# A change to a kernel

A Trainium2 kernel in raw Bass. Each change is traced through the code before it is run; then its result is given, and at the end why.

## The inputs

The reference program's inputs, by name, type and shape:

~~~text
x: float32 [8, 128, 512]
ctx_4096: float32 [8, 128, 512]
mask_BxSxS2_bk0: bool [8, 128, 128]
g_xattn: float32 [1]
g_ffn: float32 [1]
L0_xattn_position_bias: float32 [32, 128, 128]
L0_xattn_ln_weight: float32 [512]
L0_xattn_w_q: float32 [4096, 512]
L0_xattn_w_k: float32 [4096, 512]
L0_xattn_w_v: float32 [4096, 512]
L0_xattn_w_out: float32 [512, 4096]
L0_ffn_W_base: float32 [512, 512]
L0_ffn_b_base: float32 [512]
L0_ffn_W_gate: float32 [8, 512]
L0_ffn_A: float32 [8, 16, 512]
L0_ffn_B: float32 [8, 512, 16]
~~~

## The kernel

This version passes the check below. Parts that the changes do not touch are left out, as marked.

~~~python
from contextlib import ExitStack
import concourse.bass as bass
from concourse import mybir
ALU = mybir.AluOpType
ACT = mybir.ActivationFunctionType
F32 = mybir.dt.float32
F32R = mybir.dt.float32r
U8 = mybir.dt.uint8
U32 = mybir.dt.uint32
AX_X = mybir.AxisListType.X
P = 128
B = 8
D = 512
C = D // P
H = 32
GH = 4
G = H // GH
T = B * P
HALF = B // 2
E = 8
R = 16
ER = E * R
AG = ER + E
EPS = 1e-5
MASKED = -1e30
Q = 32
LAST = H - 1
BEFORE_LATE = 4 * (H - 4)
BANK = 512
def split_before(h):
    return 4 * h + 4 - (1 if isinstance(h, int) and h == H - 1 else 2 if isinstance(h, int) and h == H else 0)
def split_k(h):
    if isinstance(h, int) and h < 2:
        return 1 + 2 * h
    return split_before(h - 2) + 3
def stage_count(n, parity):
    fewer = 16 if isinstance(n, int) and n >= H - 2 else 0
    return 32 * n + (64 if parity == 0 else 32) - fewer
def bias_count(h, parity):
    return 8 * h + (16 if parity == 0 else 8)
def program(nc, x, ctx, mask, gates, bias, ln_w, w_q, w_k, w_v, w_o, w_base, b_base, w_ag, w_b, out):
    with ExitStack() as stack:
        def sb(name, shape, dt=F32):
            return stack.enter_context(nc.sbuf_tensor(name, shape, dt))
        def pb(name):
            return stack.enter_context(nc.psum_tensor(name, [P, BANK], F32))
        def sem(name):
            return stack.enter_context(nc.semaphore(name))
        xT_hi, xT_lo = sb("xT_hi", [P, C, T], F32R), sb("xT_lo", [P, C, T], F32R)
        ctxT_hi, ctxT_lo = sb("ctxT_hi", [P, C, T], F32R), sb("ctxT_lo", [P, C, T], F32R)
        acc = sb("acc", [P, B, D])
        wq_hi, wq_lo = sb("wq_hi", [P, 2, C, P], F32R), sb("wq_lo", [P, 2, C, P], F32R)
        wk_hi, wk_lo = sb("wk_hi", [P, 2, C, P], F32R), sb("wk_lo", [P, 2, C, P], F32R)
        wv_hi, wv_lo = sb("wv_hi", [P, C, GH * P], F32R), sb("wv_lo", [P, C, GH * P], F32R)
        wo_hi, wo_lo = sb("wo_hi", [P, 2, D], F32R), sb("wo_lo", [P, 2, D], F32R)
        ag_hi, ag_lo = sb("ag_hi", [P, C, AG], F32R), sb("ag_lo", [P, C, AG], F32R)
        stage = sb("stage", [P, 2, 4, D])
        qT, kT = sb("qT", [P, T]), sb("kT", [P, T])
        v = sb("v", [P, B, GH * P])
        probs, probsT = sb("probs", [P, B, P]), sb("probsT", [P, B, P])
        attn_hi, attn_lo = sb("attn_hi", [P, 2, T], F32R), sb("attn_lo", [P, 2, T], F32R)
        pos_bias = sb("pos_bias", [P, 2, P])
        mask8 = sb("mask8", [P, B, P], U8)
        mask_bias, full_bias = sb("mask_bias", [P, B, P]), sb("full_bias", [P, B, P])
        row_any, row_scale = sb("row_any", [P, B]), sb("row_scale", [P, B])
        neg_max, sums, sums_inv, prob_scale = (sb(n, [P, B]) for n in ("neg_max", "sums", "sums_inv", "prob_scale"))
        ident = sb("ident", [P, P])
        ln_w_sb = sb("ln_w_sb", [P, C])
        gates_sb, gates_tanh = sb("gates_sb", [P, 2]), sb("gates_tanh", [P, 2])
# ... lines 70 to 75 left out
        var_eps, rstd, rms_in, rms_inv, x_scale = (
            sb(n, [P, B]) for n in ("var_eps", "rstd", "rms_in", "rms_inv", "x_scale"))
        logits, top8, top_i = sb("logits", [P, 2, E]), sb("top8", [P, 2, 8]), sb("top_i", [P, 2, 8], U32)
        top_f = sb("top_f", [P, 2, 2])
        gap, ratio, ratio1, w_first, w_second = (
            sb(n, [P, 2]) for n in ("gap", "ratio", "ratio1", "w_first", "w_second"))
        route1, route2, route = (sb(n, [P, 2, E]) for n in ("route1", "route2", "route"))
        hw = sb("hw", [P, 2, ER])
        hwT_hi, hwT_lo = sb("hwT_hi", [P, 2, P], F32R), sb("hwT_lo", [P, 2, P], F32R)
        y_norm = [stage[:, t // HALF, t % HALF, :] for t in range(B)]
        wb_hi = wq_hi[:, 0, :, :].rearrange("p c n -> p (c n)")
        wb_lo = wq_lo[:, 0, :, :].rearrange("p c n -> p (c n)")
        ag_raw = stage[:, 0, 2:4, :].rearrange("p a n -> p (a n)")[:, 0:C * AG]
        x_norm = [buf[:, HALF * i:HALF * (i + 1), :] for buf in (full_bias, probs, probsT) for i in range(2)]
        x_norm += [qT[:, i * BANK:(i + 1) * BANK].rearrange("p (c n) -> p c n", c=C) for i in range(2)]
        ctx_raw = [v[:, b, :].rearrange("p (c t) -> p c t", c=C) for b in range(B)]
        proj = [pb("proj0"), pb("proj1")]
        score = [pb("score0"), pb("score1")]
        turned = [pb("turned0"), pb("turned1")]
        attended = [pb("attended0"), pb("attended1")]
        x_bank = turned + attended
        stage_loaded = [sem("stage_loaded0"), sem("stage_loaded1")]
        bias_loaded = [sem("bias_loaded0"), sem("bias_loaded1")]
# ... lines 99 to 124 left out
        y_made, y_turned, y_hi_made, y_lo_made = (
            sem(n) for n in ("y_made", "y_turned", "y_hi_made", "y_lo_made"))
        ag_projected, base_projected = sem("ag_projected"), sem("base_projected")
        experts_found, route_chain, route_made = sem("experts_found"), sem("route_chain"), sem("route_made")
        gap_made, ratio_made, hw_made, hw_turned = (
            sem(n) for n in ("gap_made", "ratio_made", "hw_made", "hw_turned"))
        hw_hi_made, hw_lo_made, delta_added = sem("hw_hi_made"), sem("hw_lo_made"), sem("delta_added")
        x1_shifted, out_made = sem("x1_shifted"), sem("out_made")
        def run_steps(eng, step):
            for h in range(GH):
                step(h, h % GH)
            with eng.Fori(1, G - 1) as g:
                for j in range(GH):
                    step(g * GH + j, j)
            for h in range(H - GH, H):
                step(h, h % GH)
        def turned_by_pe(h):
            return isinstance(h, int) and h in (0, LAST)
        def is_last(h):
            return isinstance(h, int) and h == LAST
        def is_first(h):
            return isinstance(h, int) and h == 0
        def in_last_pair(h):
            return isinstance(h, int) and h >= H - 2
        def wo_place(h, p):
            if in_last_pair(h):
                return tuple(w[:, p, :, :].rearrange("p c n -> p (c n)") for w in (wk_hi, wk_lo))
            return wo_hi[:, p, :], wo_lo[:, p, :]
        def attn_place(h, p):
            if in_last_pair(h):
                return ctxT_hi[:, p, :], ctxT_lo[:, p, :]
            return attn_hi[:, p, :], attn_lo[:, p, :]
        def pieces(h, j):
            raw = [stage[:, j % 2, i, :] for i in range(4)]
            four = [r.rearrange("p (c n) -> p c n", c=C) for r in raw]
            p = j % 2
            found = [wo_place(h, p) + (raw[0],), (wv_hi[:, j, :], wv_lo[:, j, :], raw[1])]
            if not isinstance(h, int) or h + 2 <= LAST:
                found += [(wk_hi[:, p, :, :], wk_lo[:, p, :, :], four[2]),
                          (wq_hi[:, p, :, :], wq_lo[:, p, :, :], four[3])]
            elif h == LAST - 1:
                found.append((ag_hi[:, :, :], ag_lo[:, :, :], ag_raw.rearrange("p (c n) -> p c n", c=C)))
            else:
                found.append((wb_hi, wb_lo, raw[2]))
            return found
        first_v = [(wv_hi[:, c, :], wv_lo[:, c, :], stage[:, 1, c, :]) for c in range(C)]
        first_qk = []
        for i in range(2):
            for k, (hi, lo) in enumerate(((wk_hi, wk_lo), (wq_hi, wq_lo))):
                raw = stage[:, 0, 2 * i + k, :].rearrange("p (c n) -> p c n", c=C)
                first_qk.append((hi[:, i, :, :], lo[:, i, :, :], raw))
        block = stack.enter_context(nc.Block())
        @block.sync
        def _(sp):
            def load_first(c, tiles):
                sp.dma_start(stage[:, 1, c, :], w_v[c, :, :]).then_inc(first_v_loaded[c], 16)
                for b in tiles:
                    sp.dma_start(v[:, b, :], ctx[:, b, :]).then_inc(ctx_loaded[b], 16)
            load_first(0, [0])
            load_first(1, [])
            load_first(2, [])
            load_first(3, [1, 2, 3])
            sp.dma_start(mask8[:, :, :], mask).then_inc(small_loaded, 16)
            sp.dma_start(ln_w_sb[:, :], ln_w).then_inc(small_loaded, 16)
            sp.dma_start(gates_sb[:, :], gates.partition_broadcast(P)).then_inc(small_loaded, 16)
            sp.dma_start(b_base_sb[:, :], b_base.partition_broadcast(P)).then_inc(small_loaded, 16)
            def load_x(i):
                sp.dma_start(acc[:, HALF * i:HALF * (i + 1), :],
                             x[HALF * i:HALF * (i + 1), :, :].rearrange("b p d -> p b d")).then_inc(x_loaded[i], 16)
            load_x(0)
            for b in range(4, B):
                sp.dma_start(v[:, b, :], ctx[:, b, :]).then_inc(ctx_loaded[b], 16)
            for i in range(2):
                sp.dma_start(stage[:, 0, 2 * i, :], w_k[i, :, :]).then_inc(first_qk_loaded[2 * i], 16)
                sp.dma_start(stage[:, 0, 2 * i + 1, :], w_q[i, :, :]).then_inc(first_qk_loaded[2 * i + 1], 16)
                if i == 0:
                    load_x(1)
            for i in range(2):
                sp.dma_start(pos_bias[:, i, :], bias[i, :, :]).then_inc(bias_loaded[i], 16)
            def step(n, j):
                p = j % 2
                if isinstance(n, int) and n == 1:
                    sp.wait_ge(first_v_lo_made, C)
                else:
                    sp.wait_ge(lo_made, 4 if isinstance(n, int) and n == 0 else split_before(n - 1))
                sp.dma_start(stage[:, p, 0, :], w_o[n, :, :]).then_inc(stage_loaded[p], 16)
                wide = w_base[j, :, :] if isinstance(n, int) and n >= H - GH else w_v[n + GH, :, :]
                sp.dma_start(stage[:, p, 1, :], wide).then_inc(stage_loaded[p], 16)
                if not isinstance(n, int) or n + 2 <= LAST:
                    sp.dma_start(stage[:, p, 2, :], w_k[n + 2, :, :]).then_inc(stage_loaded[p], 16)
                    sp.dma_start(stage[:, p, 3, :], w_q[n + 2, :, :]).then_inc(stage_loaded[p], 16)
                elif n == LAST - 1:
                    sp.dma_start(ag_raw, w_ag).then_inc(stage_loaded[p], 16)
                else:
                    sp.dma_start(stage[:, p, 2, :], w_b).then_inc(stage_loaded[p], 16)
                if not isinstance(n, int) or n + 2 <= LAST:
                    sp.wait_ge(bias_made, n + 1)
                    sp.dma_start(pos_bias[:, p, :], bias[n + 2, :, :]).then_inc(bias_loaded[p], 16)
            run_steps(sp, step)
            for t in range(B):
                sp.wait_ge(out_made, t + 1)
                sp.dma_start(out[t, :, :], acc[:, t, :]).then_inc(out_stored, 16)
            sp.wait_ge(out_stored, 16 * B)
        @block.gpsimd
        def _(pool):
            pool.memset(ident[:, :], 0.0).then_inc(ident_made, 1)
            pool.memset(half_neg[:, :], -0.5).then_inc(consts_made, 1)
            pool.memset(minus_one[:, :], -1.0).then_inc(consts_made, 1)
            for e in range(E):
                pool.memset(experts[:, e:e + 1], float(e)).then_inc(consts_made, 1)
            pool.wait_ge(ident_made, 1)
            pool.affine_select(out=ident[:, :], in_=ident[:, :], compare_op=ALU.not_equal, fill=1.0,
                               base=0, pattern=[[-1, P]], channel_multiplier=1).then_inc(ident_made, 1)
            pool.wait_ge(consts_made, 2 + E)
            def make_lo(piece, n):
                hi, lo, raw = piece
                pool.wait_ge(hi_made, n)
                pool.tensor_tensor(lo, raw, hi.bitcast(F32), ALU.subtract).then_inc(lo_made, 1)
# ... lines 243 to 250 left out
            def add_bias(h, j):
                p = j % 2
                pool.wait_ge(bias_loaded[p], bias_count(h, p))
                if is_first(h):
                    pool.wait_ge(mask_made, 1)
                    pool.wait_ge(x_turned, 2)
                else:
                    pool.wait_ge(scores_biased, 2 * h)
                pool.tensor_tensor(full_bias[:, :, :], mask_bias[:, :, :],
                                   pos_bias[:, p, :].unsqueeze(1).broadcast_to([P, B, P]),
                                   ALU.add).then_inc(bias_made, 1)
            add_bias(0, 0)
            def scale_probs(h):
                for half in range(2):
                    a, b = HALF * half, HALF * (half + 1)
                    pool.wait_ge(scale_made, 2 * h + half + 1)
                    pool.tensor_tensor(probs[:, a:b, :], probs[:, a:b, :],
                                       prob_scale[:, a:b].unsqueeze(2).broadcast_to([P, HALF, P]),
                                       ALU.mult).then_inc(probs_scaled, 1)
            def step(h, j):
                for i, piece in enumerate(pieces(h, j)):
                    make_lo(piece, split_before(h) + 1 + i)
                if not is_last(h):
                    scale_probs(h + 1)
                if not isinstance(h, int) or h + 2 <= LAST:
                    add_bias(h + 2, j)
# ... lines 277 to 315 left out
        def _(act):
            def make_hi(piece):
                hi, _, raw = piece
                act.activation(hi, raw, ACT.Copy).then_inc(hi_made, 1)
            def copy_v(g, t):
                act.wait_ge(v_projected, B * g + t + 1)
                if not (isinstance(g, int) and g == 0):
                    act.wait_ge(attn_made, 2 * (GH * g - 1) + t // HALF + 1)
                act.activation(v[:, t, :], proj[t % 2][:, :], ACT.Copy).then_inc(v_copied, 1)
            def first_v_hi(c):
                act.wait_ge(first_v_loaded[c], 16)
                act.activation(first_v[c][0], first_v[c][2], ACT.Copy).then_inc(first_v_hi_made, 1)
            def ctx_hi(b):
                act.wait_ge(ctx_loaded[b], 16)
                act.activation(ctxT_hi[:, :, b * P:(b + 1) * P], ctx_raw[b], ACT.Copy).then_inc(ctx_hi_made, 1)
            def x_hi(b):
                act.wait_ge(x_turned, b + 1)
                for c in range(C):
                    ins = act.activation(xT_hi[:, c, b * P:(b + 1) * P], x_bank[b % 4][:, c * P:(c + 1) * P],
                                         ACT.Identity, scale=ln_w_sb[:, c:c + 1])
                ins.then_inc(x_hi_made, 1)
            def copy_kq(h, k, half):
                act.wait_ge(qk_projected, 4 * h + 2 * k + half + 1)
                if not is_first(h):
                    act.wait_ge(scores_made, 2 * (h - 1) + half + 1)
                act.activation((kT, qT)[k][:, half * BANK:(half + 1) * BANK], proj[half][:, :],
                               ACT.Copy).then_inc(qk_copied, 1)
            first_v_hi(0)
            ctx_hi(0)
            for c in range(1, C):
                first_v_hi(c)
            def first_qk_hi(i):
                act.wait_ge(first_qk_loaded[i], 16)
                make_hi(first_qk[i])
# ... lines 350 to 376 left out
            def exp_scores(h, half):
                act.wait_ge(max_made, 2 * h + half + 1)
                for b in range(HALF * half, HALF * (half + 1)):
                    ins = act.activation(probs[:, b, :], probs[:, b, :], ACT.Exp, bias=neg_max[:, b:b + 1],
                                         scale=1.0, accum_out=sums[:, b:b + 1])
                ins.then_inc(exp_made, 1)
            def step(h, j):
# ... lines 384 to 397 left out
                if not is_last(h):
                    copy_kq(h + 1, 1, 0)
                    copy_kq(h + 1, 1, 1)
                for half in range(2 if turned_by_pe(h) else 0):
                    act.wait_ge(probs_turned, 2 * h + half + 1)
                    if not is_first(h):
                        act.wait_ge(attn_made, 2 * (h - 1) + half + 1)
                    act.activation(probsT[:, HALF * half:HALF * (half + 1), :], turned[half][:, :],
                                   ACT.Copy).then_inc(probsT_copied, 1)
                for half in range(2):
                    act.wait_ge(attn_made, 2 * h + half + 1)
                    if j % 2 == 0 and half == 0 and not is_first(h) and not in_last_pair(h):
                        act.wait_ge(out_projected, 4 * h)
                    act.activation(attn_place(h, j % 2)[0][:, half * BANK:(half + 1) * BANK], attended[half][:, :],
                                   ACT.Copy).then_inc(attn_hi_made, 1)
                    if not is_last(h):
                        exp_scores(h + 1, half)
                if j == GH - 1 and not is_last(h):
                    for t in range(B):
                        copy_v_next(h, t)
            def copy_v_next(h, t):
                act.wait_ge(v_projected, 2 * (h + 1) + t + 1)
                act.wait_ge(attn_made, 2 * h + t // HALF + 1)
                act.activation(v[:, t, :], proj[t % 2][:, :], ACT.Copy).then_inc(v_copied, 1)
            copy_kq(0, 1, 0)
            copy_kq(0, 1, 1)
            exp_scores(0, 0)
            exp_scores(0, 1)
            run_steps(act, step)
            def make_y(t):
                act.wait_ge(f_pow, 2 * t + 2)
                act.activation(y_norm[t], acc[:, t, :], ACT.Identity, bias=y_shift[:, t:t + 1],
                               scale=rstd[:, t:t + 1]).then_inc(y_made, 1)
            def y_hi(t):
                act.wait_ge(y_turned, t + 1)
                act.activation(xT_hi[:, :, t * P:(t + 1) * P],
                               attended[t % 2][:, :].rearrange("p (c t) -> p c t", c=C),
                               ACT.Copy).then_inc(y_hi_made, 1)
            def hw_hi(t):
                act.wait_ge(hw_turned, t + 1)
                if t >= 2:
                    act.wait_ge(delta_added, t - 1)
                act.activation(hwT_hi[:, t % 2, :], turned[t % 2][:, 2 * P:3 * P], ACT.Copy).then_inc(hw_hi_made, 1)
            def find_ratio(t):
                act.wait_ge(gap_made, t + 1)
                act.activation(ratio[:, t % 2:t % 2 + 1], gap[:, t % 2:t % 2 + 1], ACT.Exp).then_inc(ratio_made, 1)
            act.wait_ge(lo_made, split_before(H))
            make_y(0)
            make_y(1)
            y_hi(0)
            for t in range(B + 1):
                if t + 1 < B:
                    y_hi(t + 1)
                if t >= 1:
                    hw_hi(t - 1)
                if t < B:
                    find_ratio(t)
                if t + 2 < B:
                    make_y(t + 2)
        @block.vector
        def _(dve):
            def first_v_lo(c):
                hi, lo, raw = first_v[c]
                dve.wait_ge(first_v_hi_made, c + 1)
                dve.tensor_tensor(lo, raw, hi.bitcast(F32), ALU.subtract).then_inc(first_v_lo_made, 1)
            def ctx_lo(b):
                dve.wait_ge(ctx_hi_made, b + 1)
                at = slice(b * P, (b + 1) * P)
                dve.tensor_tensor(ctxT_lo[:, :, at], ctx_raw[b], ctxT_hi[:, :, at].bitcast(F32),
                                  ALU.subtract).then_inc(ctx_lo_made, 1)
            def norm_x(half, meanwhile):
                a, b = HALF * half, HALF * (half + 1)
                dve.wait_ge(x_loaded[half], 16)
                for t in range(a, b):
                    dve.bn_stats(stats[:, t, :], acc[:, t, :]).then_inc(f_chain, 1)
                dve.wait_ge(f_chain, 2 * b - HALF)
                for t in range(a, b):
                    dve.bn_aggr(moments[:, t, :], stats[:, t, :]).then_inc(f_chain, 1)
                dve.wait_ge(f_chain, 2 * b)
                mean, var = moments[:, a:b, 0], moments[:, a:b, 1]
                dve.tensor_scalar(var_eps[:, a:b], var, EPS, None, ALU.add).then_inc(ln_chain, 1)
                meanwhile[0]()
                dve.wait_ge(ln_pow, 2 * half + 1)
                dve.tensor_tensor(rms_in[:, a:b], var, rstd[:, a:b], ALU.mult).then_inc(ln_chain, 1)
                dve.wait_ge(ln_chain, 4 * half + 2)
                dve.tensor_tensor(rms_in[:, a:b], rms_in[:, a:b], rstd[:, a:b], ALU.mult).then_inc(ln_chain, 1)
                dve.wait_ge(ln_chain, 4 * half + 3)
                dve.tensor_scalar(rms_in[:, a:b], rms_in[:, a:b], EPS, None, ALU.add).then_inc(ln_chain, 1)
                meanwhile[1]()
                dve.wait_ge(ln_pow, 2 * half + 2)
                dve.tensor_tensor(x_scale[:, a:b], rstd[:, a:b], rms_inv[:, a:b], ALU.mult).then_inc(mask_chain, 1)
                dve.wait_ge(mask_chain, half + 1)
                for t in range(a, b):
                    dve.tensor_scalar(x_norm[t], acc[:, t, :].rearrange("p (c n) -> p c n", c=C),
                                      moments[:, t, 0:1], x_scale[:, t:t + 1],
                                      ALU.subtract, ALU.mult).then_inc(x_normed, 1)
            def begin_sums():
                dve.wait_ge(x_normed, B)
                dve.tensor_scalar(x_factor[:, :], rstd[:, :], gates_tanh[:, 0:1], None, ALU.mult).then_inc(h_made, 1)
                dve.wait_ge(h_made, 1)
                dve.tensor_tensor(x_shift[:, :], moments[:, :, 0], x_factor[:, :], ALU.mult).then_inc(h_made, 1)
                dve.wait_ge(h_made, 2)
                dve.tensor_scalar(x_factor[:, :], x_factor[:, :], 1.0, None, ALU.add).then_inc(h_made, 1)
                dve.wait_ge(h_made, 3)
                for t in range(B):
                    dve.tensor_scalar(acc[:, t, :], acc[:, t, :], x_factor[:, t:t + 1], x_shift[:, t:t + 1],
                                      ALU.mult, ALU.subtract).then_inc(h_made, 1)
            def x_lo(t):
                dve.wait_ge(x_hi_made, t + 1)
                for c in range(C):
                    at = slice(t * P, (t + 1) * P)
                    ins = dve.scalar_tensor_tensor(out=xT_lo[:, c, at], in0=x_bank[t % 4][:, c * P:(c + 1) * P],
                                                   scalar=ln_w_sb[:, c:c + 1], in1=xT_hi[:, c, at].bitcast(F32),
                                                   op0=ALU.mult, op1=ALU.subtract)
                ins.then_inc(x_lo_made, 1)
# ... lines 513 to 528 left out
            def add_scores_bias(h, half):
                a, b = HALF * half, HALF * (half + 1)
                dve.wait_ge(scores_made, 2 * h + half + 1)
                dve.wait_ge(bias_made, h + 1)
                if not is_first(h):
                    dve.wait_ge(probs_turned, 2 * (h - 1) + half + 1)
                dve.tensor_tensor(probs[:, a:b, :], score[half][:, :].rearrange("p (b k) -> p b k", b=HALF),
                                  full_bias[:, a:b, :], ALU.add).then_inc(scores_biased, 1)
            def take_max(h, half):
                a, b = HALF * half, HALF * (half + 1)
                dve.wait_ge(scores_biased, 2 * h + half + 1)
                dve.tensor_reduce(neg_max[:, a:b], probs[:, a:b, :], AX_X, ALU.max, negate=True).then_inc(max_made, 1)
            def prob_scales(h, half):
                a, b = HALF * half, HALF * (half + 1)
                dve.wait_ge(exp_made, 2 * h + half + 1)
                dve.reciprocal(sums_inv[:, a:b], sums[:, a:b]).then_inc(sums_inverted, 1)
                dve.wait_ge(sums_inverted, 2 * h + half + 1)
                dve.tensor_tensor(prob_scale[:, a:b], sums_inv[:, a:b], row_scale[:, a:b], ALU.mult).then_inc(scale_made, 1)
            def turn_probs(h):
                for half in range(2):
                    a, b = HALF * half, HALF * (half + 1)
                    dve.wait_ge(probs_scaled, 2 * h + half + 1)
                    dve.wait_ge(attn_made, 2 * (h - 1) + half + 1)
                    for rows in range(0, P, Q):
                        for cols in range(0, P, Q):
                            ins = dve.transpose(probsT[cols:cols + Q, a:b, rows:rows + Q],
                                                probs[rows:rows + Q, a:b, cols:cols + Q])
                    ins.then_inc(probs_turned, 1)
            def attn_rest(h, j, half):
                dve.wait_ge(attn_hi_made, 2 * h + half + 1)
                at = slice(half * BANK, (half + 1) * BANK)
                hi, lo = attn_place(h, j % 2)
                dve.tensor_tensor(lo[:, at], attended[half][:, :], hi[:, at].bitcast(F32),
                                  ALU.subtract).then_inc(attn_lo_made, 1)
            def add_out(n, t):
                dve.wait_ge(out_projected, n + 1)
                dve.tensor_tensor(acc[:, t, :], proj[t % 2][:, :], acc[:, t, :], ALU.add).then_inc(out_added, 1)
            def step(h, j):
# ... lines 567 to 574 left out
                if is_last(h):
                    add_out(BEFORE_LATE + B - 1, B - 1)
                    return
                n = None
                if isinstance(h, int) and h == LAST - 1:
                    n = BEFORE_LATE
                elif j % 2 == 1 and not (isinstance(h, int) and h == LAST - 2):
                    n = 4 * (h - 1)
                if n is None or j == GH - 1:
# ... lines 584 to 586 left out
                if n is not None:
                    if isinstance(h, int) and h == 1:
                        dve.wait_ge(h_made, 3 + B)
                    else:
                        dve.wait_ge(out_added, n)
                    for t in range(B - 1 if isinstance(h, int) and h == LAST - 1 else B):
                        add_out(n + t, t)
                        if t in (1, 3) and j != GH - 1:
                            prob_scales(h + 1, t // 2)
                    if j != GH - 1 and not turned_by_pe(h + 1):
                        turn_probs(h + 1)
            add_scores_bias(0, 0)
            take_max(0, 0)
            add_scores_bias(0, 1)
            take_max(0, 1)
            prob_scales(0, 0)
            prob_scales(0, 1)
            begin_sums()
            run_steps(dve, step)
            def make_x1(t):
                dve.wait_ge(out_projected, BEFORE_LATE + B + t + 1)
                if t == 0:
                    dve.wait_ge(out_added, BEFORE_LATE + B)
                dve.tensor_tensor(acc[:, t, :], score[t % 2][:, :], acc[:, t, :], ALU.add).then_inc(x1_made, 1)
                dve.wait_ge(x1_made, t + 1)
                n = 2 * B + 2 * t
                dve.bn_stats(stats[:, t, :], acc[:, t, :]).then_inc(f_chain, 1)
                dve.wait_ge(f_chain, n + 1)
                dve.bn_aggr(moments[:, t, :], stats[:, t, :]).then_inc(f_chain, 1)
                dve.wait_ge(f_chain, n + 2)
                dve.tensor_scalar(var_eps[:, t:t + 1], moments[:, t, 1:2], EPS, None, ALU.add).then_inc(f_var, 1)
            def y_lo(t):
                dve.wait_ge(y_hi_made, t + 1)
                at = slice(t * P, (t + 1) * P)
                dve.tensor_tensor(xT_lo[:, :, at], attended[t % 2][:, :].rearrange("p (c t) -> p c t", c=C),
                                  xT_hi[:, :, at].bitcast(F32), ALU.subtract).then_inc(y_lo_made, 1)
            route_steps = [0]
            def after(ins):
                route_steps[0] += 1
                ins.then_inc(ln_chain, 1)
                dve.wait_ge(ln_chain, 2 * 4 + route_steps[0])
            def find_experts(t):
                p = t % 2
                one = slice(p, p + 1)
                dve.wait_ge(ag_projected, t + 1)
                after(dve.tensor_copy(logits[:, p, :], turned[p][:, ER:AG]))
                after(dve.max(top8[:, p, :], logits[:, p, :]))
                if t >= 2:
                    dve.wait_ge(ratio_made, t - 1)
                    dve.wait_ge(route_made, t - 1)
                dve.tensor_tensor(gap[:, one], top8[:, p, 1:2], top8[:, p, 0:1], ALU.subtract).then_inc(gap_made, 1)
                after(dve.max_index(top_i[:, p, :], top8[:, p, :], logits[:, p, :]))
                dve.tensor_copy(top_f[:, p, :], top_i[:, p, 0:2]).then_inc(experts_found, 1)
            def weigh(t):
                p = t % 2
                dve.wait_ge(route_made, t + 1)
                if t >= 2:
                    dve.wait_ge(hw_turned, t - 1)
                dve.tensor_tensor(hw[:, p, :].rearrange("p (e r) -> p e r", e=E),
                                  turned[p][:, 0:ER].rearrange("p (e r) -> p e r", e=E),
                                  route[:, p, :].unsqueeze(2).broadcast_to([P, E, R]), ALU.mult).then_inc(hw_made, 1)
            def hw_lo(t):
                dve.wait_ge(hw_hi_made, t + 1)
                dve.tensor_tensor(hwT_lo[:, t % 2, :], turned[t % 2][:, 2 * P:3 * P], hwT_hi[:, t % 2, :].bitcast(F32),
                                  ALU.subtract).then_inc(hw_lo_made, 1)
            def finish(t):
                dve.wait_ge(delta_added, t + 1)
                dve.wait_ge(x1_shifted, t + 1)
                dve.scalar_tensor_tensor(out=acc[:, t, :], in0=proj[t % 2][:, :], scalar=gates_tanh[:, 1:2],
                                         in1=acc[:, t, :], op0=ALU.mult, op1=ALU.add).then_inc(out_made, 1)
            for t in range(3):
                make_x1(t)
            y_lo(0)
            for t in range(B + 2):
                if 1 <= t <= B:
                    weigh(t - 1)
                if t >= 2:
                    finish(t - 2)
                if t + 3 < B:
                    make_x1(t + 3)
                if t + 1 < B:
                    y_lo(t + 1)
                if t < B:
                    find_experts(t)
                if 1 <= t <= B:
                    hw_lo(t - 1)
        @block.tensor
        def _(pe):
            def product(to, left, right, start=True, stop=True, waits=None):
                n = len(left)
                waits = waits or {}
                for i, ((lh, ll), (rh, rl)) in enumerate(zip(left, right)):
                    if i in waits:
                        pe.wait_ge(*waits[i])
                    pe.matmul(to, lh, rh, start=(start and i == 0), stop=False)
                    pe.matmul(to, lh, rl, start=False, stop=False)
                    ins = pe.matmul(to, ll, rh, start=False, stop=(stop and i == n - 1))
                return ins
            def chunks(hi, lo):
                return [(hi[:, c, :], lo[:, c, :]) for c in range(C)]
            def project_v(t, waits=None):
                at = slice(t * P, (t + 1) * P)
                product(proj[t % 2][:, :], chunks(ctxT_hi[:, :, at], ctxT_lo[:, :, at]),
                        chunks(wv_hi, wv_lo), waits=waits).then_inc(v_projected, 1)
            def turn_x(t):
                pe.wait_ge(x_normed, t + 1)
                if t >= 4:
                    pe.wait_ge(x_lo_made, t - 3)
                for c in range(C):
                    ins = pe.transpose(x_bank[t % 4][:, c * P:(c + 1) * P], x_norm[t][:, c, :], ident[:, :])
                ins.then_inc(x_turned, 1)
            pe.wait_ge(ident_made, 2)
            for t in range(B):
                pe.wait_ge(ctx_lo_made, t + 1)
                if t >= 2:
                    pe.wait_ge(v_copied, t - 1)
                project_v(t, waits={c: (first_v_lo_made, c + 1) for c in range(C)} if t == 0 else None)
                if t == 4:
                    for i in range(HALF):
                        turn_x(i)
            operands = ((wk_hi, wk_lo, ctxT_hi, ctxT_lo), (wq_hi, wq_lo, xT_hi, xT_lo))
            def project_half(h, p, k, half):
                w_hi, w_lo, x_hi, x_lo = operands[k]
                at = slice(half * BANK, (half + 1) * BANK)
                product(proj[half][:, :], chunks(w_hi[:, p, :, :], w_lo[:, p, :, :]),
                        chunks(x_hi[:, :, at], x_lo[:, :, at])).then_inc(qk_projected, 1)
            def project_qk(h, j):
                p = (j + 1) % 2
                for k in range(2):
                    pe.wait_ge(lo_made, split_k(h) + k)
                    for half in range(2):
                        if k == 1:
                            pe.wait_ge(qk_copied, 4 * h + half + 1)
                        elif p == 1 and not (isinstance(h, int) and h in (1, LAST)):
                            pe.wait_ge(out_added, 4 * (h - 3) + B - 1 + half)
                        else:
                            pe.wait_ge(qk_copied, 4 * (h - 1) + 3 + half)
                        project_half(h, p, k, half)
            def make_scores(h, half):
                pe.wait_ge(qk_copied, 4 * h + 3 + half)
                if not is_first(h):
                    pe.wait_ge(scores_biased, 2 * (h - 1) + half + 1)
                for b in range(HALF * half, HALF * (half + 1)):
                    at = slice(b * P, (b + 1) * P)
                    ins = pe.matmul(score[half][:, (b % HALF) * P:(b % HALF + 1) * P], qT[:, at], kT[:, at],
                                    start=True, stop=True)
                ins.then_inc(scores_made, 1)
            def turn_probs(h):
                for half in range(2):
                    pe.wait_ge(probs_scaled, 2 * h + half + 1)
                    if is_first(h):
                        pe.wait_ge(x_lo_made, B)
                    for b in range(HALF * half, HALF * (half + 1)):
                        ins = pe.transpose(turned[half][:, (b % HALF) * P:(b % HALF + 1) * P], probs[:, b, :],
                                           ident[:, :])
                    ins.then_inc(probs_turned, 1)
            def attend(h, j, half):
                if turned_by_pe(h):
                    pe.wait_ge(probsT_copied, (0 if is_first(h) else 2) + half + 1)
                else:
                    pe.wait_ge(probs_turned, 2 * h + half + 1)
                if j == 0:
# ... lines 749 to 751 left out
                for b in range(HALF * half, HALF * (half + 1)):
                    ins = pe.matmul(attended[half][:, (b % HALF) * P:(b % HALF + 1) * P],
                                    v[:, b, j * P:(j + 1) * P], probsT[:, b, :], start=True, stop=True)
                ins.then_inc(attn_made, 1)
            def out_tile(h, t, bank):
                at = slice(t * P, (t + 1) * P)
                pair = [(attn_place(h - 1 + i, i), wo_place(h - 1 + i, i)) for i in range(2)]
                waits = {1: (attn_lo_made, 2 * h + t // HALF + 1)} if t % HALF == 0 else None
                product(bank[:, :], [(hi[:, at], lo[:, at]) for (hi, lo), _ in pair], [w for _, w in pair],
                        waits=waits).then_inc(out_projected, 1)
            def project_out(h, j):
                pe.wait_ge(lo_made, split_before(h) + 1)
                for t in range(B):
                    if t >= 2:
                        pe.wait_ge(out_added, 4 * (h - 1) + t - 1)
                    elif j == GH - 1:
                        pe.wait_ge(v_copied, 2 * (h + 1) + B - 1 + t)
                    else:
                        pe.wait_ge(qk_copied, 4 * (h + 1) + 3 + t)
                    out_tile(h, t, proj[t % 2])
            def project_out_late(t):
                if t >= 2:
                    pe.wait_ge(out_added, BEFORE_LATE + t - 1)
                else:
                    pe.wait_ge(qk_copied, 4 * LAST + 3 + t)
                out_tile(LAST - 2, t, proj[t % 2])
            def step(h, j):
                if is_last(h):
# ... lines 780 to 783 left out
                    project_out_late(B - 1)
                    return
                project_qk(h + 1, j)
                if is_first(h):
# ... lines 788 to 791 left out
                if j == GH - 1:
                    pe.wait_ge(lo_made, split_before(h) + 2)
                    for t in range(B):
                        if t < 2:
                            pe.wait_ge(qk_copied, 4 * (h + 1) + 3 + t)
                        else:
                            pe.wait_ge(v_copied, 2 * (h + 1) + t - 1)
                        project_v(t)
                if isinstance(h, int) and h == LAST - 1:
                    for t in range(B - 2):
                        project_out_late(t)
                elif j % 2 == 1 and not (isinstance(h, int) and h == LAST - 2):
                    project_out(h, j)
            pe.wait_ge(lo_made, split_k(0))
            for half in range(2):
                turn_x(HALF + 2 * half)
                turn_x(HALF + 2 * half + 1)
                pe.wait_ge(v_copied, B - 1 + half)
                project_half(0, 0, 0, half)
            pe.wait_ge(lo_made, split_k(0) + 1)
            for half in range(2):
                pe.wait_ge(qk_copied, half + 1)
                pe.wait_ge(x_lo_made, HALF * (half + 1))
                project_half(0, 0, 1, half)
            make_scores(0, 0)
            make_scores(0, 1)
            run_steps(pe, step)
            def last_out(t):
                if t >= 2:
                    pe.wait_ge(x1_made, t - 1)
                else:
                    pe.wait_ge(scores_biased, 2 * LAST + t + 1)
                out_tile(LAST, t, score[t % 2])
            def turn_y(t):
                pe.wait_ge(y_made, t + 1)
                if t >= 2:
                    pe.wait_ge(y_lo_made, t - 1)
                else:
                    pe.wait_ge(attn_lo_made, 2 * LAST + t + 1)
                for c in range(C):
                    ins = pe.transpose(attended[t % 2][:, c * P:(c + 1) * P], y_norm[t][:, c * P:(c + 1) * P],
                                       ident[:, :])
                ins.then_inc(y_turned, 1)
            def turned_y(t):
                at = slice(t * P, (t + 1) * P)
                return chunks(xT_hi[:, :, at], xT_lo[:, :, at])
            def project_ag(t):
                pe.wait_ge(y_lo_made, t + 1)
                if t >= 2:
                    pe.wait_ge(hw_lo_made, t - 1)
                else:
                    pe.wait_ge(probsT_copied, 2 + t + 1)
                product(turned[t % 2][:, 0:AG], turned_y(t), chunks(ag_hi, ag_lo)).then_inc(ag_projected, 1)
            def project_base(t):
                if t >= 2:
                    pe.wait_ge(out_made, t - 1)
                else:
                    pe.wait_ge(out_added, BEFORE_LATE + B - 1 + t)
                product(proj[t % 2][:, :], turned_y(t), chunks(wv_hi, wv_lo), stop=False).then_inc(base_projected, 1)
            def turn_hw(t):
                pe.wait_ge(hw_made, t + 1)
                pe.transpose(turned[t % 2][:, 2 * P:3 * P], hw[:, t % 2, :], ident[:, :]).then_inc(hw_turned, 1)
            def add_delta(t):
                pe.wait_ge(hw_lo_made, t + 1)
                product(proj[t % 2][:, :], [(hwT_hi[:, t % 2, :], hwT_lo[:, t % 2, :])], [(wb_hi, wb_lo)],
                        start=False).then_inc(delta_added, 1)
            pe.wait_ge(lo_made, split_before(H))
            for t in range(4):
                last_out(t)
            turn_y(0)
            for t in range(B + 1):
                if t + 4 < B:
                    last_out(t + 4)
                if t + 1 < B:
                    turn_y(t + 1)
                if t < B:
                    project_ag(t)
                if t >= 1:
                    turn_hw(t - 1)
                if t < B:
                    project_base(t)
                if t >= 1:
                    add_delta(t - 1)
def kernel(x, ctx_4096, mask_BxSxS2_bk0, g_xattn, g_ffn, L0_xattn_position_bias, L0_xattn_ln_weight, L0_xattn_w_q,
           L0_xattn_w_k, L0_xattn_w_v, L0_xattn_w_out, L0_ffn_W_base, L0_ffn_b_base, L0_ffn_W_gate, L0_ffn_A,
           L0_ffn_B):
    import numpy as np
    import concourse.bacc as bacc
    from concourse.bass_utils import run_bass_kernel_spmd
    def by_head(w):
        return np.asarray(w).reshape(H, P, C, P).transpose(0, 3, 2, 1).reshape(H, P, D)
    ag = np.concatenate([np.asarray(L0_ffn_A).reshape(ER, D), np.asarray(L0_ffn_W_gate)], axis=0)
    laid = {
        "x": x,
        "ctx": np.asarray(ctx_4096).reshape(B, P, C, P).transpose(3, 0, 2, 1).reshape(P, B, D),
        "mask": np.asarray(mask_BxSxS2_bk0).transpose(1, 0, 2),
        "gates": np.concatenate([np.asarray(g_xattn), np.asarray(g_ffn)]),
        "bias": L0_xattn_position_bias,
        "ln_w": np.asarray(L0_xattn_ln_weight).reshape(C, P).T,
        "w_q": by_head(L0_xattn_w_q),
        "w_k": by_head(L0_xattn_w_k),
        "w_v": np.asarray(L0_xattn_w_v).reshape(G, GH * P, C, P).transpose(0, 2, 3, 1).reshape(G * C, P, GH * P),
        "w_o": np.asarray(L0_xattn_w_out).T.reshape(H, P, D),
        "w_base": np.asarray(L0_ffn_W_base).T.reshape(C, P, D),
        "b_base": L0_ffn_b_base,
        "w_ag": ag.reshape(AG, C, P).transpose(2, 1, 0).reshape(P, C * AG),
        "w_b": np.asarray(L0_ffn_B).transpose(0, 2, 1).reshape(ER, D),
    }
    nc = bacc.Bacc("TRN2", target_bir_lowering=False, num_devices=1)
    arrays, args = {}, []
    for name, a in laid.items():
        a = np.ascontiguousarray(a)
        arrays[f"in_{name}"] = a
        args.append(nc.dram_tensor(f"in_{name}", a.shape, mybir.dt.from_np(a.dtype), kind="ExternalInput").ap())
    args.append(nc.dram_tensor("out_dram", (B, P, D), F32, kind="ExternalOutput").ap())
    program(nc, *args)
    r = run_bass_kernel_spmd(nc, [arrays], core_ids=[0])
    return r.results[0]["out_dram"]
~~~

## The check

Each version is built for the chip and then run in the instruction-level simulator with its race detector on. The run must end, and the outputs must be finite and agree with the reference within bounds. A version can fail by a data race, a semaphore race, a deadlock, NaN or inf, wrong values, a read of memory that it has not written, or a refusal by the build. The simulator fills memory that was never written with NaN and refuses most reads of bytes that still belong to an earlier tile. The race detector takes semaphore waits and drains, with what follows from them, as order. Queue order serves between TensorE's matmuls and transposes, except in the row-tile case below; on another engine it does not order a compute instruction's write after an earlier compute instruction's read, whatever the distance. It also counts as data races, when nothing orders them, two engines on one PSUM bank and 32-partition quadrant, reads included; two matmuls from different row tiles of one tiling mode into one bank and quadrant; and two Pool instructions in which different Q7 cores both read or both write the same 16 partitions, the cores being counted from each operand's start partition. A wait on an engine's compute instruction covers its earlier compute instructions. Most reads of SBUF or PSUM bytes last written under another tensor's name are refused, padding included.

## Change 1, to the kernel above

~~~diff
--- before.py
+++ after.py
@@ -24,6 +24,7 @@
 EPS = 1e-5
 MASKED = -1e30
 Q = 32
+WARM_UP = 9
 LAST = H - 1
 BEFORE_LATE = 4 * (H - 4)
 BANK = 512
@@ -450,8 +451,10 @@
                     y_hi(t + 1)
                 if t >= 1:
                     hw_hi(t - 1)
-                if t < B:
+                if t < B - 1:
                     find_ratio(t)
+                if t == B - 2:
+                    find_ratio(B - 1)
                 if t + 2 < B:
                     make_y(t + 2)
         @block.vector
@@ -658,18 +661,20 @@
                 make_x1(t)
             y_lo(0)
             for t in range(B + 2):
+                if t >= 2:
+                    finish(t - 2)
                 if 1 <= t <= B:
                     weigh(t - 1)
-                if t >= 2:
-                    finish(t - 2)
                 if t + 3 < B:
                     make_x1(t + 3)
                 if t + 1 < B:
                     y_lo(t + 1)
-                if t < B:
+                if t < B - 1:
                     find_experts(t)
                 if 1 <= t <= B:
                     hw_lo(t - 1)
+                if t == B - 2:
+                    find_experts(B - 1)
         @block.tensor
         def _(pe):
             def product(to, left, right, start=True, stop=True, waits=None):
@@ -696,6 +701,8 @@
                     ins = pe.transpose(x_bank[t % 4][:, c * P:(c + 1) * P], x_norm[t][:, c, :], ident[:, :])
                 ins.then_inc(x_turned, 1)
             pe.wait_ge(ident_made, 2)
+            for _ in range(WARM_UP):
+                pe.matmul(score[0][:, 0:P], ident[:, :], ident[:, :], start=True, stop=True)
             for t in range(B):
                 pe.wait_ge(ctx_lo_made, t + 1)
                 if t >= 2:
@@ -837,9 +844,7 @@
                 return chunks(xT_hi[:, :, at], xT_lo[:, :, at])
             def project_ag(t):
                 pe.wait_ge(y_lo_made, t + 1)
-                if t >= 2:
-                    pe.wait_ge(hw_lo_made, t - 1)
-                else:
+                if t < 2:
                     pe.wait_ge(probsT_copied, 2 + t + 1)
                 product(turned[t % 2][:, 0:AG], turned_y(t), chunks(ag_hi, ag_lo)).then_inc(ag_projected, 1)
             def project_base(t):
@@ -864,10 +869,12 @@
                     last_out(t + 4)
                 if t + 1 < B:
                     turn_y(t + 1)
-                if t < B:
+                if t < B - 1:
                     project_ag(t)
                 if t >= 1:
                     turn_hw(t - 1)
+                if t == B - 2:
+                    project_ag(B - 1)
                 if t < B:
                     project_base(t)
                 if t >= 1:
~~~

### Trace

1. The diff, hunk by hunk:
   - A constant `WARM_UP = 9` is added.
   - ACT tail: `find_ratio(7)` moves from trip 7 to trip 6, after `find_ratio(6)`. It touches `gap`, `ratio`, `gap_made`, `ratio_made`.
   - DVE tail: `finish(t - 2)` now precedes `weigh(t - 1)`, and `find_experts(7)` moves to the end of trip 6, after `hw_lo(5)`. These touch `acc`, `proj`, `turned`, `logits`, `top8`, `gap`, `top_i`, `top_f`.
   - PE start: nine matmuls of `ident` by `ident` into `score[0][:, 0:P]`.
   - `project_ag`: the wait `hw_lo_made >= t - 1` for t >= 2 is removed. It guarded bank `turned[t % 2]`.
   - PE tail: `project_ag(7)` moves from trip 7 to trip 6, between `turn_hw(5)` and `project_base(6)`.

2. Warm-up. `ident` is complete at `pe.wait_ge(ident_made, 2)`, which stands just before the loop: the memset gives 1 and the affine_select gives 2. The operands are [128,128] F32 in SBUF and the output is 128 fp32 columns of one bank, the same form as the score matmuls. Is another engine in bank `score0`? Its first printed reader is `add_scores_bias(0, 0)`, which waits for `scores_made >= 1`, incremented by `make_scores(0, 0)` later on PE. The nine writes repeat one place on one row tile, where queue order serves and where the Trainium skill says matmuls complete in program order. `make_scores` begins each block with `start=True`, so nothing accumulates on the warm-up values. No semaphore changes count. This hunk closes.

3. DVE order. Could `finish` before `weigh` form a cycle? Trip 2 begins with `finish(0)`, which needs `delta_added >= 1`. On PE, `add_delta(0)` is at the end of trip 1 and needs `hw_lo_made >= 1`, given by `hw_lo(0)` in DVE trip 1. Before it PE needs `hw_made >= 1` from `weigh(0)` in DVE trip 1, and `project_base(1)` needs only `out_added`. For trip 5, `finish(3)` needs `add_delta(3)` from PE trip 4; `project_base(4)` there needs `out_made >= 3`, met by `finish(2)` in DVE trip 4. The last trip, 9, has `finish(7)` needing `add_delta(7)` from PE trip 8, after `hw_lo(7)` in DVE trip 8. No printed cycle appears. `x1_shifted` is incremented on lines left out, so that side is not judged.

4. The moved experts and ratio. DVE trip 6 runs `finish(4)`, `weigh(5)`, `y_lo(7)`, `find_experts(6)`, `hw_lo(5)`, `find_experts(7)`. The last needs `ag_projected >= 8`; PE reaches `project_ag(7)` once `hw_made >= 6`, given by `weigh(5)` earlier in that trip, and `y_lo_made >= 8`, also earlier. `hw_lo(5)` needs `hw_hi_made >= 6`; ACT trip 6 runs `hw_hi(5)` before either `find_ratio`. The overwrite of `gap[1]` waits for `ratio_made >= 6` and `route_made >= 6`, covering tile 5. `after` counts its own steps in issue order, so the `ln_chain` targets still match. No printed deadlock; `weigh_experts` is left out.

5. The removed wait, for ordinary tiles. `project_ag(t)` writes bank `turned[t % 2]`, columns 0 to 135, on all four quadrants. Tile t-2 has its `hw` transpose in columns 256 to 383 of that bank, read by ACT `hw_hi(t - 2)` and DVE `hw_lo(t - 2)`. Disjoint columns do not help: the Trainium skill's PSUM page says accesses from two engines to one bank and quadrant collide whatever the address. Does another wait give the order?
   - t = 2: PE trip 1 ends with `add_delta(0)`, whose `pe.wait_ge(hw_lo_made, t + 1)` asks for 1. `project_ag(2)` follows in trip 2. The old wait also asked for 1.
   - t = 4: `add_delta(2)` in trip 3 asks for 3, equal to the old target.
   - t = 6: `add_delta(4)` in trip 5 asks for 5, equal to the old target.

   `hw_lo(t - 2)` itself waits for `hw_hi_made`, so ACT's read is covered too. For t = 2 to 6 the removed wait was redundant.

6. The removed wait, for the moved tile. PE trip 6 now reads: `turn_y(7)`, `project_ag(6)`, `turn_hw(5)`, `project_ag(7)`, `project_base(6)`, `add_delta(5)`. The old target for t = 7 was `hw_lo_made >= 6`. The latest such wait before `project_ag(7)` is that of `add_delta(4)`, for 5. The one for 6 is in `add_delta(5)`, which comes after. Is 6 implied otherwise?
   - `project_ag(7)` waits for `y_lo_made >= 8`. DVE increments this in `y_lo(7)`, issued in trip 6 before `hw_lo(5)`, so it covers `weigh(5)` but not `hw_lo(5)`.
   - `y_lo(7)` follows `y_hi_made >= 8`; ACT issues `y_hi(7)` before `hw_hi(5)`, so ACT's read is not covered.
   - `turn_hw(5)` waits for `hw_made >= 6`, given by `weigh(5)`, again before both readers.

   `hw_hi(5)` waits for `hw_turned >= 6`, which `turn_hw(5)` itself gives, and then reads `turned[1][:, 2 * P:3 * P]`. At that moment PE is free to issue the twelve matmuls of `project_ag(7)` into `turned[1][:, 0:AG]`. Nothing orders them with the ACT read, nor with the DVE read in `hw_lo(5)`. Same bank `turned1`, all four quadrants.

7. Does the conflict damage an ordering in another place? `weigh(5)` and `find_experts(5)` read `turned[1]` columns 0 to 135 before `hw_made` reaches 6, so their data is safe. `start=True` clears written-bits only, so columns 256 to 383 keep their data. The remaining fault is the bank conflict. `turn_hw(7)` in trip 8 waits for `hw_made >= 8`, after `weigh(7)` and, in DVE order, after `find_experts(7)`; that closes.

8. Weighing. Warm-up, the `finish` swap, and the dropped wait for tiles 2 to 6 hold on the printed lines. For tile 7 the move to trip 6 passes ahead of `add_delta(5)`, the only remaining wait that would replace the dropped one. The missing order exists on every schedule, and the two accesses follow directly from `turn_hw(5)`. The forecast is a data race on PSUM bank `turned1`, between `project_ag(7)` on TensorE and `hw_hi(5)` on ScalarE, with `hw_lo(5)` on VectorE as the second pair.

Verdict before the run: it fails with a data race (chance of passing: 4 in 100).

### Result

The version failed with a data race.

~~~text
PsumBankConflict: PSUM bank conflict (core 0): Activation READ(turned1) and the earlier PE WRITE(turned1) both use PSUM bank 5, partitions 0-31, and nothing orders them: the earlier instruction is PE instruction #3862 and engine Activation is only synchronized with PE instructions through #3850.
Prior Instruction I-4741 :  PE Matmult out=[dt.float32@turned1_set:[[512, 128], [1, 136]]] in=[dt.float32r@ag_hi_set+408:[[544, 128], [1, 136]], dt.float32r@xT_lo_set+3968:[[4096, 128], [1, 128]]] start_tensor_calc=False stop_tensor_calc=True tile_size=(128, 128) tile_position=(0, 0)  update:S[ag_projected]++1
Current Instruction I-1431 : ACT Activation wait:S[delta_added]>=4 out=[dt.float32r@hwT_hi_set+128:[[256, 128], [1, 128]]] in=[dt.float32@turned1_set+256:[[512, 128], [1, 128]], 0, 1, 0] func=ActivationFunctionType.Copy  update:S[hw_hi_made]++1
~~~

## Trying a fix

Step 6 found it: `xT_lo+3968` (3 * 1024 + 7 * 128) is `project_ag(7)`, PE #3862; ACT's `delta_added>=4` is `hw_hi(5)`, ordered only through #3850, `turn_hw(5)`. Tile 7 alone needs `hw_lo_made >= 6` back; moving the call behind `add_delta(5)` would also undo its placement.

~~~diff
--- before.py
+++ after.py
@@ -847,4 +847,6 @@
                 if t < 2:
                     pe.wait_ge(probsT_copied, 2 + t + 1)
+                elif t == B - 1:
+                    pe.wait_ge(hw_lo_made, t - 1)
                 product(turned[t % 2][:, 0:AG], turned_y(t), chunks(ag_hi, ag_lo)).then_inc(ag_projected, 1)
             def project_base(t):
~~~

The wait for 6 follows `hw_lo(5)`, which itself waits for `hw_hi(5)`, so both reads of `turned1` precede the twelve matmuls. The risk is a deadlock: `hw_lo(5)` needs `turn_hw(5)`, `project_ag(6)` and `turn_y(7)`, all issued earlier on PE, and precedes `find_experts(7)` on DVE, so no cycle appears. No count changes. The left-out Pool code for routing remains the main doubt about a second, hidden fault. Chance of passing: 91 in 100.

The patched version passed the check.

The pass confirms that a wait for `hw_lo(5)` closes the conflict and brings no deadlock; the patched version was not run on a chip. The patch cures the fault. It gives up an overlap: `project_base(6)`, behind `project_ag(7)` in PE order, is now also held until `hw_lo(5)`. By the printed order, placing the waiting call between `project_base(6)` and `add_delta(5)` would avoid that; it was not run. The remark on Pool's routing code rests on left-out lines.

## Why change 1 failed

The deciding rule, from the check and the PSUM page of the Trainium skill, is that two engines on one bank and quadrant need order even at disjoint columns. In the passing kernel `project_ag(7)` had its own wait for 6 and followed `add_delta(5)`, which waits for the same. On a chip an overlap raises `PSUM_COLLISION` and mostly gives the reader wrong data, so a run on a chip can give wrong output (not run).

The trace in hindsight. The forecast of a data race was right, and step 6 decided it. The result confirms the ACT pair; the second pair, `hw_lo(5)` on DVE against `project_ag(7)`, was not reported, and the patched version orders it by the same wait. Step 5's claim that the dropped wait was redundant for tiles 2 to 6 holds on recount, and the patched version passes without it there. The pass fits the `finish` swap, the warm-up and the early `find_experts(7)`, all of which it keeps, though none was tested alone. Step 3 left `x1_shifted` and step 4 left `weigh_experts` open, both on unprinted lines.

To carry over. When a PSUM product is moved ahead in its queue and its own wait is dropped as implied by another wait, recheck for the moved tile that the implying wait still comes first, and count every other engine's access to the same bank and quadrant, disjoint columns included.
